# A change to a kernel

A Trainium2 kernel in raw Bass. Each change is traced through the code before it is run; then its result is given, and at the end why.

## The inputs

From the reference program:

~~~python
kernel_name = 'mk_seq_preln_d1_jaxref_r4_0fe826'
_drawn_inputs = setup_inputs
def setup_inputs(seed: int=0):
    np.random.seed(seed)
    _w = jnp.asarray
    def _L0_attn_setup():
        import jax, jax.numpy as jnp
        import numpy as np
        N_HEADS = 16
        key = jax.random.key(seed)
        ks = jax.random.split(key, 6)
        B, C, E = (2, 512, 256)
        s = 1.0 / np.sqrt(E)
        return {'x': jax.random.normal(ks[0], (B, C, E), jnp.float32), 'Wq': jax.random.normal(ks[1], (E, E), jnp.float32) * s, 'Wk': jax.random.normal(ks[2], (E, E), jnp.float32) * s, 'Wv': jax.random.normal(ks[3], (E, E), jnp.float32) * s, 'Wo': jax.random.normal(ks[4], (E, E), jnp.float32) * s, 'bo': jnp.zeros((E,), jnp.float32)}
    _L0_attn_in = _L0_attn_setup()
    def _L0_ffn_setup():
        import jax, jax.numpy as jnp
        import numpy as np
        BLOCK_SIZE = 32
        FP6_E2M3_MAX = 7.5
        def _build_fp6_e2m3_grid():
            vals = set()
            for bits in range(64):
                s = bits >> 5 & 1
                e = bits >> 3 & 3
                m = bits & 7
                v = m / 8.0 if e == 0 else (1.0 + m / 8.0) * 2.0 ** (e - 1)
                vals.add(-v if s else v)
            return np.array(sorted(vals), dtype=np.float32)
        _GRID = jnp.asarray(_build_fp6_e2m3_grid())
        def _nearest_on_grid(x, grid):
            idx = jnp.clip(jnp.searchsorted(grid, x), 0, grid.shape[0] - 1)
            idx_lo = jnp.maximum(idx - 1, 0)
            v_hi = grid[idx]
            v_lo = grid[idx_lo]
            return jnp.where(jnp.abs(x - v_lo) <= jnp.abs(x - v_hi), v_lo, v_hi)
        def _mx_quantize(t, eps=1e-30):
            rows, K = t.shape
            blocks = t.reshape(rows, K // BLOCK_SIZE, BLOCK_SIZE)
            scales = jnp.maximum(jnp.max(jnp.abs(blocks), axis=-1) / FP6_E2M3_MAX, eps)
            q = _nearest_on_grid(blocks / scales[..., None], _GRID)
            return (q, scales)
        key = jax.random.key(seed)
        k1, k2, k3 = jax.random.split(key, 3)
        x = jax.random.normal(k1, (8, 2048, 256), dtype=jnp.float32)
        weight = jax.random.normal(k2, (256, 256), dtype=jnp.float32) * 0.02
        bias = jax.random.normal(k3, (256,), dtype=jnp.float32) * 0.02
        return {'x': x, 'weight': weight, 'bias': bias}
    _L0_ffn_in = _L0_ffn_setup()
    _d = {'L0_attn_x': _L0_attn_in['x'], 'L0_attn_Wq': _L0_attn_in['Wq'], 'L0_attn_Wk': _L0_attn_in['Wk'], 'L0_attn_Wv': _L0_attn_in['Wv'], 'L0_attn_Wo': _L0_attn_in['Wo'], 'L0_attn_bo': _L0_attn_in['bo'], 'L0_ffn_weight': _L0_ffn_in['weight'], 'L0_ffn_bias': _L0_ffn_in['bias']}
    _x0 = _d['L0_attn_x']
    _d['L0_attn_x'] = jax.random.normal(jax.random.fold_in(jax.random.key(seed), 1), (4, 2048, 256), dtype=_x0.dtype)
    del _x0
    return _d
def setup_inputs(seed=0):
    import zlib
    import numpy as np
    out = dict(_drawn_inputs(seed))
    spreads = {'L0_attn_bo': (0.0, 0.1)}
    factors = {'L0_ffn_bias': 2.938}
    for name, (base, spread) in spreads.items():
        noise = np.random.default_rng([zlib.crc32(name.encode()), seed]).standard_normal(out[name].shape)
        drawn = base * np.exp(spread * noise) if base else spread * noise
        out[name] = jnp.asarray(drawn.astype(out[name].dtype))
    for name, factor in factors.items():
        out[name] = (out[name] * factor).astype(out[name].dtype)
    return out
~~~

## The kernel

This version passes the check below. Parts that the changes do not touch are left out, as marked.

~~~python
import concourse.bass as bass
from concourse import mybir
from contextlib import ExitStack
F32 = mybir.dt.float32
BF16 = mybir.dt.bfloat16
I32 = mybir.dt.int32
ALU = mybir.AluOpType
ACT = mybir.ActivationFunctionType
AX = mybir.AxisListType
P = 128
B, C, E = 4, 2048, 256
H, D = 16, 16
HG = 4
NG = B * H // HG
CHUNK = 512
NCH = B * C // CHUNK
TILES = CHUNK // P
QC = C // CHUNK
KB = C // P
EH = E // P
LEVELS = 3
ROWS = 6 * D
VW = D + 1
# ... lines 24 to 26 left out
LOWEST = -3e38
# ... lines 28 to 32 left out
QC_ORDER = list(range(QC - 1, 1, -1)) + [0, 1]
def key_blocks(qc):
    diagonal, full = [TILES * qc + j for j in range(TILES)], list(range(TILES * qc))
# ... lines 36 to 39 left out
    return mixed + full
STEPS = [(qc, kb) for qc in QC_ORDER for kb in key_blocks(qc)]
NS = len(STEPS)
STARTS = [s for s in range(NS) if s == 0 or STEPS[s][0] != STEPS[s - 1][0]]
ENDS = [s - 1 for s in STARTS[1:]] + [NS - 1]
DIAGONAL = [s for s, (qc, kb) in enumerate(STEPS) if kb >= TILES * qc]
# ... lines 46 to 68 stand in the diff
    return CHUNK - max(kb - TILES * qc, 0) * P
def piece_width(n4):
    t, c = PIECES[n4 // HG]
# ... lines 72 to 78 stand in the diff
    for s in range(len(room)):
        limit = sum(room[:s + 1]) / sum(room) * sum(cost)
        mine = []
        while n4 < NP * HG and done + cost[n4] / 2 <= limit and room[s]:
            mine.append(n4)
            done += cost[n4]
            n4 += 1
        at.append(mine)
    assert n4 == NP * HG
# ... lines 88 to 94 stand in the diff
def layer_kernel(nc, x, wq, wk, wv, wo, bo, wf, bf, out):
    qk_scratch = nc.dram_tensor("qk_scratch", [2, LEVELS, E, B * C], BF16, kind="Internal").ap()
    v_scratch = nc.dram_tensor("v_scratch", [B, QC, H // HG, P, TILES * HG * VW], F32, kind="Internal").ap()
    ctx_scratch = nc.dram_tensor("ctx_scratch", [B, QC, H // HG, P, TILES * HG * D], F32, kind="Internal").ap()
    x_dram = x.rearrange("b (n j p) e -> (b n) p j e", p=P, j=TILES)
    out_dram = out.rearrange("b (n j p) e -> (b n) p j e", p=P, j=TILES)
    with ExitStack() as stack:
        def sbuf(name, shape, dt=F32):
            return stack.enter_context(nc.sbuf_tensor(name, [P] + shape, dt))
        def sem(name):
            return stack.enter_context(nc.semaphore(name))
        ident = sbuf("ident", [P])
        identb = sbuf("identb", [P], BF16)
        maskb = sbuf("maskb", [P], BF16)
        zerob = sbuf("zerob", [CHUNK], BF16)
        eps = sbuf("eps", [1])
        w_q = sbuf("w_q", [EH, E])
        w_k = sbuf("w_k", [EH, E])
        w_v = sbuf("w_v", [EH, E])
        w_o = sbuf("w_o", [EH, E])
        w_f = sbuf("w_f", [EH, E])
        w_fT = sbuf("w_fT", [EH, E])
        bias_o = sbuf("bias_o", [E])
        bias_f = sbuf("bias_f", [E])
        ones_row = sbuf("ones_row", [P])
        x_in = [sbuf(f"x_in{u}", [TILES, E]) for u in range(2)]
        stats = sbuf("stats", [TILES, 6])
        moments = sbuf("moments", [TILES, 2])
        deviation = sbuf("deviation", [TILES])
        inv_dev = sbuf("inv_dev", [TILES])
        ARENA = 16 * 1024
        arena = sbuf("arena", [ARENA])
        taken = [0]
        def view(n):
            a = taken[0]
            taken[0] += n
            assert taken[0] <= ARENA
            return arena[:, a:a + n]
        xn = [view(TILES * E).rearrange("p (j e) -> p j e", j=TILES) for u in range(2)]
        xnT = [view(EH * CHUNK).rearrange("p (e n) -> p e n", e=EH) for u in range(2)]
        rest = [view(CHUNK) for m in range(4)]
        parts = [[view(LEVELS * CHUNK // 2).bitcast(BF16).rearrange("p (l n) -> p l n", l=LEVELS)
                  for m in range(4)] for u in range(2)]
# ... lines 138 to 153 stand in the diff
        taken[0] = 0
        ctx_in = [view(TILES * E).rearrange("p (j e) -> p j e", j=TILES) for u in range(2)]
        ctxT = view(EH * CHUNK).rearrange("p (e n) -> p e n", e=EH)
        xdT = view(EH * CHUNK).rearrange("p (e n) -> p e n", e=EH)
        x_mid = [view(TILES * E).rearrange("p (j e) -> p j e", j=TILES) for u in range(2)]
# ... lines 159 to 164 left out
        y_out = [probs[u][:, 0:TILES * E // CHUNK, :].rearrange("p a (j e) -> p (a j) e", e=E) for u in range(2)]
        NB = TILES * E // BLOCK
        HALF = TILES * E // 2
        block_max = sbuf("block_max", [NB])
        block_scale = [sbuf(f"block_scale{u}", [NB]) for u in range(2)]
        inv_scale = sbuf("inv_scale", [NB])
        psum = stack.enter_context(nc.psum_tensor("psum", [P, 8, CHUNK], F32))
        bank = [psum[:, i, :] for i in range(8)]
        acc_bank, turn_bank = bank[ACC_BANK], bank[TURN_BANK]
        turned_x, proj_bank, v_bank = psum[:, 0:2, :], bank[2:4], bank[4]
        turned_ctx, turned_xd, attn_pair, ffn_pair = psum[:, 0:2, :], psum[:, 2:4, :], psum[:, 4:6, :], bank[6:8]
# ... lines 176 to 179 left out
        vchain = sem("vchain")
# ... lines 181 to 196 left out
        kq_loaded = [[sem(f"kq_loaded{u}_{c}") for c in range(QC)] for u in range(2)]
        v_loaded = [sem(f"v_loaded{u}") for u in range(2)]
        row_loaded = [sem(f"row_loaded{u}") for u in range(2)]
# ... lines 200 to 202 left out
        piece_used = sem("piece_used")
        neg_ready = sem("neg_ready")
        rows_turned = sem("rows_turned")
        rows_ready = sem("rows_ready")
        scores_ready = sem("scores_ready")
# ... lines 208 to 212 left out
        ctx_ready = sem("ctx_ready")
# ... lines 214 to 223 left out
        dev2_ready = sem("dev2_ready")
# ... lines 225 to 245 left out
        def done(eng, semaphore, value):
            eng.wait_ge(semaphore, value + unit[semaphore.name])
        def wait_alone(eng, semaphore, value):
            eng.wait_ge(semaphore, value)
            eng.sem_inc(waits_passed, 1)
        def done_alone(eng, semaphore, value):
            wait_alone(eng, semaphore, value + unit[semaphore.name])
        def chunk_steps(eng, step, deep, loop_end=NCH):
            first = (deep - 1) + (deep - 1) % 2
# ... lines 255 to 261 left out
        def before_first(g):
            return isinstance(g, int) and g < 0
        def first_use(chunk):
            return isinstance(chunk[1], int) and chunk[1] == 0
        def steps(eng, step, finish):
# ... lines 267 to 272 left out
            half = NG // 2 - 1
            for p in range(TURN_LAG, NS + TURN_LAG):
                step(2 * half, half, 0, p, 1)
            for p in range(TURN_LAG, NS):
                step(2 * half + 1, half, 1, p, 0)
            finish(NG - 1)
        def groups(eng, body):
            with eng.Fori(0, NG // 2 - 1) as i:
                body(i * 2, i, 0, False, False)
                body(i * 2 + 1, i, 1, False, False)
            i = NG // 2 - 1
# ... lines 284 to 286 left out
        def _(sp):
            for semaphore, n in started:
                sp.sem_inc(semaphore, n)
            def load_weights():
                for w_sb, w in ((w_q, wq), (w_k, wk), (w_v, wv), (w_o, wo)):
                    sp.dma_start(w_sb[:, :, :], w.rearrange("(e p) n -> p e n", p=P)).then_inc(weights_loaded, 16)
                sp.dma_start(w_f[:, :, :], wf.rearrange("(e p) n -> p e n", p=P)).then_inc(weights_loaded, 16)
                sp.dma_start(bias_o[0:1, :], bo.rearrange("(a n) -> a n", a=1)).then_inc(weights_loaded, 16)
                sp.dma_start(bias_f[0:1, :], bf.rearrange("(a n) -> a n", a=1)).then_inc(weights_loaded, 16)
            K_STACK = ((0, 3, 0, 1), (3, 2, 0, 1), (5, 1, 0, 1))
            Q_STACK = ((0, 3, 0, 0), (3, 2, 1, 0), (5, 1, 2, 0))
            def load_rows(g, half, u, c):
                batch_tokens = (g // QC) * C + c * CHUNK
                head_row = (g % QC) * HG * D
                for which, rows, stack_ in ((0, q_rows, Q_STACK), (1, k_rows, K_STACK)):
                    for first, count, part, step in stack_:
# ... lines 303 to 311 stand in the diff
                             .rearrange("a c g p n -> (a g p) c n")).then_inc(v_loaded[u], 16)
            def first_rows(k):
                g, c = divmod(k - ROWS_STEP, QC)
                if g == 0 and c == 0:
                    for u in range(2):
                        done_alone(sp, qk_stored[u], 64 * QC // 2)
                        done_alone(sp, v_stored[u], 16 * QC // 2)
                if 0 <= g < 2:
                    load_rows(g, 0, g, QC - 1 - c)
                    if c == QC - 1:
                        load_values(g, g)
            def load_store(new, middle, old):
                if new:
                    n, half, u = new
                    if not first_use(new):
                        wait_alone(sp, xn_ready, n - 1)
                    sp.dma_start(x_in[u][:, :, :], x_dram[bass.ds(n, 1), :, :, :].rearrange("a p j e -> (a p) j e")
                                 ).then_inc(x_loaded[u], 16)
                    if isinstance(n, int) and n == 0:
                        load_weights()
                if old:
                    n, half, u = old
                    for m in range(4):
                        wait_alone(sp, low_ready, n * 4 + m + 1)
                        sp.dma_start(
                            qk_scratch[m // 2, :, (m % 2) * P:(m % 2 + 1) * P, bass.ds(n * CHUNK, CHUNK)]
                            .rearrange("l p n -> p l n"), parts[u][m]).then_inc(qk_stored[u], 16)
                    wait_alone(sp, v_copied, n * 2 + 2)
                    sp.dma_start(
                        v_scratch.rearrange("b c g p n -> (b c) p g n")[bass.ds(n, 1), :, :, :]
                        .rearrange("a p g n -> (a p) g n"),
# ... lines 343 to 359 stand in the diff
                    for v in range(2):
                        done_alone(sp, ctx_stored[v], 16 * NG * QC // 2)
                if not first_use(new):
                    wait_alone(sp, ctx_turned, n - 1)
                for g in range(H // HG):
                    src = ctx_scratch.rearrange("b c g p n -> (b c) g p n")[bass.ds(n, 1), g, :, :]
                    sp.dma_start(ctx_in[u][:, :, g * HG * D:(g + 1) * HG * D],
                                 src.rearrange("a p (j n) -> (a p) j n", j=TILES)).then_inc(ctx_loaded[u], 16)
                if not first_use(new):
                    wait_alone(sp, mid_x_ready, n - 1)
                sp.dma_start(x_in[u][:, :, :], x_dram[bass.ds(n, 1), :, :, :].rearrange("a p j e -> (a p) j e")
                             ).then_inc(x_again[u], 16)
            def feed(g, half, u, last_pair, last):
                def refill(c, step):
                    if not last_pair:
                        wait_alone(sp, scores_ready, (g * NS + step + 1) * HG)
                        load_rows(g + 2, half + 1, u, c)
                def store_ctx(j):
                    done_alone(sp, ctx_ready, g * QC + j + 1)
                    sp.dma_start(
# ... lines 380 to 394 stand in the diff
                    done_alone(sp, values_done, g * NS + NS + 1)
                    load_values(g + 2, u)
                if last:
                    for v in range(2):
                        done_alone(sp, ctx_stored[v], 16 * (NG * QC // 2 - 2))
                        load_c((v, 0, v))
                store_ctx(3)
            groups(sp, feed)
            def load_store_c(new, middle, old, oldest):
                if new and not first_use(new):
                    load_c(new)
                if oldest:
                    n, half, u = oldest
                    done_alone(sp, y_ready, n + 1)
                    sp.dma_start(out_dram[bass.ds(n, 1), :, :, :].rearrange("a p j e -> (a p) j e"), y_out[u]
                                 ).then_inc(y_stored[u], 16)
            chunk_steps(sp, load_store_c, 4)
            for u in range(2):
                done_alone(sp, y_stored[u], 16 * NCH // 2)
        @block.gpsimd
        def _(pool):
# ... lines 416 to 425 left out
            for u in range(2):
                nc.gpsimd.memset(k_rows[u][ROWS:ROWS + LEVELS, :, :], 1.0).then_inc(one_rows_ready, 1)
                pool.wait_ge(one_rows_ready, u + 1)
            def low_parts(new, old):
                if old:
                    n, half, u = old
                    for m in range(4):
                        pool.wait_ge(mid_ready, n * 4 + m + 1)
                        nc.gpsimd.tensor_tensor(out=parts[u][m][:, 2, :], in0=rest[m], in1=parts[u][m][:, 1, :],
                                                op=ALU.subtract).then_inc(low_ready, 1)
            chunk_steps(pool, low_parts, 2)
            def mask(g, half, u, last_pair, last):
                for d, s in enumerate(DIAGONAL):
                    qc, kb = STEPS[s]
                    j = kb - TILES * qc
                    wait_alone(pool, probs_ready, (g * NS + s) * HG + HG)
# ... lines 442 to 448 left out
            def elementwise(new, middle, old):
                if middle:
# ... lines 451 to 457 left out
                    for a in range(2):
# ... lines 459 to 461 left out
                        nc.gpsimd.tensor_tensor(
# ... lines 463 to 465 left out
                            .broadcast_to([P, NB // 2, BLOCK]), op=ALU.mult).then_inc(xd_ready, 1)
            chunk_steps(pool, elementwise, 3)
        @block.scalar
        def _(act):
# ... lines 470 to 517 left out
            def stage_b(g, half, u, p, more):
                group, s, parity = (g, p, u) if p < NS else (g + 1, p - NS, 1 - u)
                kind = parity if more > 1 or (p < NS and more) else LAST_GROUP
                a = CHUNK - step_width(s)
                done(act, values_done, group * NS + s - NPROBS + 2)
                for h in range(HG):
                    n = s * HG + h
                    act.wait_ge(scores_ready, group * NS * HG + n + 1)
                    nc.scalar.activation(probs[s % NPROBS][:, h, a:CHUNK],
                                         bank[ring_bank(SCORE_BANKS, kind, n)][:, a:CHUNK],
                                         ACT.Exp, scale=SCALE).then_inc(probs_ready, 1)
                for j, end in enumerate(ENDS):
                    if p == end + COPY_LAG and not before_first(g):
                        copy_acc(g * QC + j, g * NS + end + 1)
            steps(act, stage_b, lambda g: copy_acc(g * QC + QC - 1, g * NS + NS))
            def stage_c(new, middle, old):
# ... lines 534 to 538 left out
                if old:
                    n, half, u = old
                    act.wait_ge(xd_turned, n + 1)
                    done(act, ffn_ready, n)
# ... lines 543 to 545 left out
                    act.wait_ge(var2_ready, n + 1)
                    nc.scalar.activation(deviation[:, :], moments[:, :, 1], ACT.Sqrt, bias=eps[:, 0:1]
                                         ).then_inc(dev2_ready, 1)
            chunk_steps(act, stage_c, 3)
        @block.vector
        def _(dve):
# ... lines 552 to 558 stand in the diff
            def link(instruction):
                links[0] += 1
                instruction.then_inc(weights_chain, 1)
                dve.wait_ge(weights_chain, links[0])
            def chained(base, per, order):
                count = [0]
                def link_(instruction):
                    count[0] += 1
                    assert count[0] <= per
                    instruction.then_inc(vchain, 1)
                    dve.wait_ge(vchain, base + order * per + count[0])
                return link_
            def quantise(t, lo, hi, amax, scale, inv, blocks, link, link_hi):
                t3 = t.rearrange("p (a b) -> p a b", b=BLOCK)
                link(nc.vector.tensor_reduce(amax, t3, AX.X, ALU.max, apply_absolute_value=True))
                link(nc.vector.tensor_scalar(scale, amax, 1.0 / FP6_MAX, MIN_SCALE, ALU.mult, ALU.max))
                link(nc.vector.reciprocal(inv, scale))
                link(nc.vector.tensor_tensor(out=t3, in0=t3, in1=inv[:, :, None].broadcast_to([P, blocks, BLOCK]),
                                             op=ALU.mult))
                link(nc.vector.tensor_scalar(lo.bitcast(I32), t.bitcast(I32), EXPONENT, None, ALU.bitwise_and))
                link_hi(nc.vector.tensor_scalar(hi, lo, 1.0, ROUND + 0.125, ALU.max, ALU.mult))
                link(nc.vector.tensor_scalar(lo, lo, 1.0, ROUND, ALU.max, ALU.mult))
# ... lines 581 to 586 left out
            def round_weights():
                for total, shift in ((w_even, w_lo), (w_odd, w_hi)):
                    link(nc.vector.tensor_tensor(out=total, in0=wf_flat, in1=shift, op=ALU.add))
                    link(nc.vector.tensor_tensor(out=total, in0=total, in1=shift, op=ALU.subtract))
                link(nc.vector.tensor_tensor(out=w_even, in0=w_even, in1=w_odd, op=ALU.min))
                nc.vector.tensor_tensor(out=wf_flat.rearrange("p (a b) -> p a b", b=BLOCK),
                                        in0=w_even.rearrange("p (a b) -> p a b", b=BLOCK),
                                        in1=block_scale[0][:, 0:WB][:, :, None].broadcast_to([P, WB, BLOCK]),
                                        op=ALU.mult).then_inc(wf_ready, 1)
            def copy_turned_weights():
                dve.wait_ge(wf_turned, 1)
                nc.vector.tensor_copy(w_fT[:, :, :], bank[MAX_BANKS[-1]].rearrange("p (e n) -> p e n", e=EH)
                                      ).then_inc(wfT_ready, 1)
            def take_piece(group, u, n4):
                t, c = PIECES[n4 // HG]
# ... lines 602 to 608 stand in the diff
            def stage_a(new, old):
                def left(m):
                    n, half, u = old
                    dve.wait_ge(high_ready, n * 4 + m + 1)
                    if not (isinstance(n, int) and n == 0):
                        dve.wait_ge(low_ready, n * 4 + m - 3)
                    nc.vector.tensor_tensor(out=rest[m], in0=proj_bank[m % 2], in1=parts[u][m][:, 0, :],
                                            op=ALU.subtract).then_inc(rest_ready, 1)
                if new:
                    n, half, u = new
                    link_ = chained(base_a, PER_A, n)
                    dve.wait_ge(x_loaded[u], half * 16 + 16)
                    for j in range(TILES):
                        ins = nc.vector.bn_stats(stats[:, j, :], x_in[u][:, j, :])
                    link_(ins)
                    dve.sem_inc(waits_passed, 1)
                    for j in range(TILES):
                        ins = nc.vector.bn_aggr(moments[:, j, :], stats[:, j, :])
                    ins.then_inc(var_ready, 1)
                k = new[0] if new else NCH
                pieces = FIRST_PIECES_AT[k] if isinstance(k, int) else []
                def take(slot):
                    for n4 in share(pieces, slot, SLOTS):
                        take_piece(0, 0, n4)
                if isinstance(k, int) and k == PIECES_STEP:
# ... lines 634 to 638 left out
                if new:
                    dve.wait_ge(dev_ready, n + 1)
                    link_(nc.vector.reciprocal(inv_dev[:, :], deviation[:, :]))
                    if not first_use(new):
                        dve.wait_ge(xn_turned, n - 1)
                    for j in range(TILES):
                        ins = nc.vector.tensor_scalar(xn[u][:, j, :], x_in[u][:, j, :], moments[:, j, 0:1],
                                                      inv_dev[:, j:j + 1], ALU.subtract, ALU.mult)
                    ins.then_inc(xn_ready, 1)
# ... lines 648 to 651 left out
                    take(2 + m)
                if isinstance(k, int) and k == WEIGHTS_STEP:
                    scale_weights()
                if isinstance(k, int) and k == WEIGHTS_STEP + 1:
                    round_weights()
# ... lines 657 to 683 stand in the diff
                nc.vector.reciprocal(inv_den[:, :, :], turned[:, :, :, D]).then_inc(den_inverted, 1)
                dve.wait_ge(den_inverted, g * QC + j + 1)
                done(dve, ctx_stored[j % 2], (g * (QC // 2) + j // 2) * 16)
                nc.vector.tensor_tensor(out=ctx_out[j % 2][:, :, :, :], in0=turned[:, :, :, 0:D],
# ... lines 688 to 710 stand in the diff
                    link_ = chained(base_c, PER_C, n)
                    def link_hi(instruction):
                        instruction.then_inc(round_ready, 1)
                        dve.wait_ge(round_ready, n + 1)
                    dve.wait_ge(x_again[u], half * 16 + 16)
                    dve.wait_ge(attn_ready, n + 1)
                    if not first_use(middle):
                        done(dve, y_ready, n - 1)
# ... lines 719 to 721 left out
                    for j in range(TILES):
                        ins = nc.vector.bn_stats(stats[:, j, :], x_mid[u][:, j, :])
                    ins.then_inc(mid_x_ready, 1)
                    wait_alone(dve, mid_x_ready, n + 1)
                    for j in range(TILES):
                        ins = nc.vector.bn_aggr(moments[:, j, :], stats[:, j, :])
                    ins.then_inc(var2_ready, 1)
                    dve.wait_ge(dev2_ready, n + 1)
                    link_(nc.vector.reciprocal(inv_dev[:, :], deviation[:, :]))
                    if not first_use(middle):
                        dve.wait_ge(xd_ready, n * 2 - 2)
                    for j in range(TILES):
                        ins = nc.vector.tensor_scalar(xn2[u][:, j * E:(j + 1) * E], x_mid[u][:, j, :],
                                                      moments[:, j, 0:1], inv_dev[:, j:j + 1],
                                                      ALU.subtract, ALU.mult)
                    link_(ins)
                    quantise(xn2[u], lo_round, hi_round[u], block_max[:, :], block_scale[u][:, :],
                             inv_scale[:, :], NB, link_, link_hi)
                    link_(nc.vector.tensor_tensor(out=even_sum[u], in0=xn2[u], in1=lo_round, op=ALU.add))
                    nc.vector.tensor_tensor(out=even_sum[u], in0=even_sum[u], in1=lo_round, op=ALU.subtract
                                            ).then_inc(even_ready, 1)
                if old:
                    n, half, u = old
                    done(dve, ffn_ready, n + 1)
                    done(dve, y_stored[u], half * 16)
# ... lines 747 to 759 left out
        def _(pe):
# ... lines 761 to 763 left out
            def max_piece(group, u, n4, wait_bank=True):
                t, c = PIECES[n4 // HG]
                h = n4 % HG
                diagonal = c == t // TILES
                width = piece_width(n4)
# ... lines 769 to 775 stand in the diff
                    ins = nc.tensor.matmul(dst[:, width - P:width], identb[:, :], maskb[:, :],
                                           start=False, stop=True)
                ins.then_inc(piece_ready, 1)
            def turn_weights():
                pe.wait_ge(wf_ready, 1)
                for o in range(EH):
                    for e in range(EH):
                        ins = nc.tensor.transpose(bank[MAX_BANKS[-1]][:, e * E + o * P:e * E + (o + 1) * P],
                                                  w_f[:, o, e * P:(e + 1) * P], ident[:, :])
                ins.then_inc(wf_turned, 1)
            def stage_a(new, old):
                k = new[0] if new else NCH
                pieces = FIRST_PIECES_AT[k] if isinstance(k, int) else []
                def make(slot):
                    for n4 in share(pieces, slot, SLOTS):
                        if first_of_chunk(n4):
                            pe.wait_ge(kq_loaded[0][PIECES[n4 // HG][1]], KQ_DMAS * 16)
                        if n4 == RING - 1:
                            pe.wait_ge(wfT_ready, 1)
                        max_piece(0, 0, n4, wait_bank=False)
                def project(m):
                    n, half, u = old
                    if not (isinstance(n, int) and n == 0 and m < 2):
                        pe.wait_ge(rest_ready, n * 4 + m - 1)
                    w = (w_q, w_k)[m // 2]
                    for e in range(EH):
                        ins = nc.tensor.matmul(proj_bank[m % 2], w[:, e, (m % 2) * P:(m % 2 + 1) * P],
                                               xnT[u][:, e, :], start=(e == 0), stop=(e == EH - 1))
                    ins.then_inc(proj_ready, 1)
                def project_v(j2):
# ... lines 806 to 808 left out
                    for j in range(2):
                        for e in range(EH):
                            t = 2 * j2 + j
                            ins = nc.tensor.matmul(v_bank[:, j * E:(j + 1) * E],
                                                   xnT[u][:, e, t * P:(t + 1) * P], w_v[:, e, :],
                                                   start=(e == 0), stop=(e == EH - 1))
                    ins.then_inc(v_ready, 1)
                if old:
                    pe.wait_ge(xnT_ready, old[0] + 1)
                    project(0)
                    if isinstance(k, int) and k == PIECES_STEP:
# ... lines 820 to 829 left out
                if new:
                    n, half, u = new
                    pe.wait_ge(xn_ready, n + 1)
                    for e in range(EH):
                        for j in range(TILES):
                            ins = nc.tensor.transpose(turned_x[:, e, j * P:(j + 1) * P],
                                                      xn[u][:, j, e * P:(e + 1) * P], ident[:, :])
                    ins.then_inc(xn_turned, 1)
                if old:
                    project_v(1)
                    make(5)
            chunk_steps(pe, stage_a, 2, ROWS_STEP)
            pe.wait_ge(xnT_ready, NCH)
            pe.wait_ge(rest_ready, 4 * NCH)
# ... lines 844 to 852 stand in the diff
            def head_scores(g, u, s, h, kind):
# ... lines 854 to 864 stand in the diff
                a = max(kb - TILES * qc, 0) * P
                if s in DIAGONAL:
                    pe.wait_ge(probs_masked, g * len(DIAGONAL) + DIAGONAL.index(s) + 1)
                else:
                    pe.wait_ge(probs_ready, (g * NS + s) * HG + HG)
                if s in STARTS:
                    done(pe, acc_copied, g * QC + STARTS.index(s))
                for h in range(HG):
                    ins = nc.tensor.matmul(psum[32 * h:32 * h + VW, ACC_BANK, a:CHUNK],
                                           v_in[u][:, kb, h * VW:(h + 1) * VW], probs[s % NPROBS][:, h, a:CHUNK],
                                           start=(s in STARTS), stop=(s in ENDS))
                ins.then_inc(values_done, 1)
            def turn_acc(cc):
                done(pe, acc_copied, cc + 1)
                done(pe, ctx_ready, cc)
                for j in range(TILES):
# ... lines 881 to 899 stand in the diff
                    elif more:
# ... lines 901 to 915 stand in the diff
                    values(g + 1, 1 - u, p - 1 - NS)
                elif not before_first(g):
                    values(g, u, p - 1)
            def finish(g):
                values(g, g % 2, NS - 1)
                turn_acc(g * QC + QC - 1)
            steps(pe, stage_b, finish)
            pe.wait_ge(probs_ready, HG * NG * NS)
            def linear(banks, xT, w, bias):
                for a in range(2):
                    nc.tensor.matmul(banks[a], ones_row[0:1, :], bias[0:1, None, :].broadcast_to([1, 2, E]),
                                     start=True, stop=False)
                    for j in range(2):
                        for e in range(EH):
                            t = 2 * a + j
                            ins = nc.tensor.matmul(banks[a][:, j * E:(j + 1) * E], xT[:, e, t * P:(t + 1) * P],
                                                   w[:, e, :], start=False, stop=(j == 1 and e == EH - 1))
                return ins
            def stage_c(new, middle, old):
                if new:
                    n, half, u = new
                    pe.wait_ge(ctx_loaded[u], half * 64 + 64)
                    for e in range(EH):
                        for j in range(TILES):
                            ins = nc.tensor.transpose(turned_ctx[:, e, j * P:(j + 1) * P],
                                                      ctx_in[u][:, j, e * P:(e + 1) * P], ident[:, :])
                    ins.then_inc(ctx_turned, 1)
                if old:
                    n, half, u = old
                    done(pe, xdT_ready, n)
                    for a in range(2):
                        pe.wait_ge(xd_ready, n * 2 + a + 1)
                        for e in range(EH):
                            for j in (2 * a, 2 * a + 1):
                                ins = nc.tensor.transpose(turned_xd[:, e, j * P:(j + 1) * P],
                                                          xd[u][:, j, e * P:(e + 1) * P], ident[:, :])
                    ins.then_inc(xd_turned, 1)
# ... lines 953 to 983 left out
~~~

## The check

Each version is built for the chip and then run in the instruction-level simulator with its race detector on. The run must end, and the outputs must be finite and agree with the reference within bounds. A version can fail by a data race, a semaphore race, a deadlock, NaN or inf, wrong values, a read of memory that it has not written, or a refusal by the build. The simulator fills memory that was never written with NaN and refuses most reads of bytes that still belong to an earlier tile. The race detector takes semaphore waits and drains, with what follows from them, as order. Queue order serves between TensorE's matmuls and transposes, except in the row-tile case below; on another engine it does not order a compute instruction's write after an earlier compute instruction's read, whatever the distance. It also counts as data races, when nothing orders them, two engines on one PSUM bank and 32-partition quadrant, reads included; two matmuls from different row tiles of one tiling mode into one bank and quadrant; and two Pool instructions in which different Q7 cores both read or both write the same 16 partitions, the cores being counted from each operand's start partition. A wait on an engine's compute instruction covers its earlier compute instructions. Most reads of SBUF or PSUM bytes last written under another tensor's name are refused, padding included.

## Change 1, to the kernel above

~~~diff
--- before.py
+++ after.py
@@ -46,23 +46,28 @@
 NPROBS = 4
 COPY_LAG = 2
 TURN_LAG = 4
-PIECES = [(t, c) for c in reversed(range(QC)) for t in range(TILES * c, KB)]
+LATE, EARLY = 0, 1
+HALF_TILES = KB // 2
+HALF_OF = [EARLY if t < HALF_TILES else LATE for t in range(KB)]
+PIECES = [(t, c) for part in (LATE, EARLY) for c in reversed(range(QC)) for t in range(TILES * c, KB)
+          if HALF_OF[t] == part]
 NP = len(PIECES)
+NP_LATE = sum(HALF_OF[t] == LATE for t, c in PIECES) * HG
 KQ_DMAS = 12
-MAX_FIRST, MAX_LAST = 0, 35
-MAX_ROWS_STEP = 36
 RING = 3
 SCORE_BANKS, ACC_BANK, TURN_BANK, MAX_BANKS = [0, 1, 2], 3, 4, [5, 6, 7]
 LAST_GROUP = 2
-LAST_BANKS = SCORE_BANKS[1:] + SCORE_BANKS[:1] + MAX_BANKS
+LAST_FIRST = (TURN_LAG + 1) * HG
+LAST_BANKS = SCORE_BANKS + MAX_BANKS
 def ring_bank(banks, kind, n):
-    return LAST_BANKS[n % len(LAST_BANKS)] if kind == LAST_GROUP else banks[(n + kind) % RING]
+    if kind == LAST_GROUP and n >= LAST_FIRST:
+        return LAST_BANKS[(n - LAST_FIRST) % len(LAST_BANKS)]
+    return banks[(n + kind % 2) % RING] if kind != LAST_GROUP else banks[(n + 1) % RING]
 def heads_before(kind, n, heads):
-    size = len(LAST_BANKS) if kind == LAST_GROUP else RING
-    if n >= size:
-        return n - size + 1
-    if kind:
-        return min(n - RING + 1, 0)
+    if kind == LAST_GROUP and n >= LAST_FIRST + len(LAST_BANKS):
+        return n - len(LAST_BANKS) + 1
+    if kind or n >= RING:
+        return n - RING + 1
     return max(m - heads + 1 for m in range(heads) if (m + 1) % RING in range(n + 1))
 def step_width(s):
     qc, kb = STEPS[s]
@@ -72,7 +77,7 @@
     return CHUNK if c < t // TILES else (t % TILES + 1) * P
 def first_of_chunk(n4):
     t, c = PIECES[n4 // HG]
-    return n4 % HG == 0 and t == TILES * c
+    return n4 % HG == 0 and t == max(TILES * c, HALF_TILES)
 def spread_pieces(room):
     cost = [piece_width(n4) + 64 for n4 in range(NP * HG)]
     at, done, n4 = [], 0, 0
@@ -88,7 +93,11 @@
     return at
 def share(pieces, slot, slots):
     return pieces[slot * len(pieces) // slots:(slot + 1) * len(pieces) // slots]
-PIECES_AT = spread_pieces([step_width(s) if MAX_FIRST <= s <= MAX_LAST else 0 for s in range(NS)])
+PIECES_AT = spread_pieces([step_width(p % NS) if p >= TURN_LAG else 0 for p in range(NS + TURN_LAG)])
+LATE_SPLIT = min(p for p in range(NS) if NP_LATE - 1 in PIECES_AT[p])
+LATE_TURN = LATE_SPLIT + 1
+EARLY_SPLIT, EARLY_TURN = TURN_LAG, TURN_LAG + 1
+assert LATE_TURN < NS - 2
 ROWS_STEP, WEIGHTS_STEP, PIECES_STEP = QC + 2, QC + 2, QC + 4
 FIRST_PIECES_AT = spread_pieces([int(k >= PIECES_STEP) for k in range(NCH + 1)])
 SLOTS = 6
@@ -138,16 +147,16 @@
         v_out = [view(H // HG * TILES * HG * VW).rearrange("p (g j h d) -> p g j h d", g=H // HG, j=TILES, h=HG)
                  for u in range(2)]
         k_rows = [sbuf(f"k_rows{u}", [HG, C], BF16) for u in range(2)]
-        q_rows = [sbuf(f"q_rows{u}", [HG, C], BF16) for u in range(2)]
+        q_rows = [sbuf(f"q_rows{u}", [2, HG, C // 2], BF16) for u in range(2)]
         v_in = [sbuf(f"v_in{u}", [KB, HG * VW]) for u in range(2)]
         probs = [sbuf(f"probs{u}", [HG, CHUNK]) for u in range(2)]
         probs += [arena[:, ARENA - k * HG * CHUNK:ARENA - (k - 1) * HG * CHUNK]
                   .rearrange("p (h n) -> p h n", h=HG) for k in (1, 2)]
         acc_sb = sbuf("acc_sb", [CHUNK])
-        max_parts = sbuf("max_parts", [HG, KB, QC])
-        maxima = sbuf("maxima", [HG * KB])
-        neg_rest = sbuf("neg_rest", [HG * KB])
-        neg_max = sbuf("neg_max", [LEVELS, HG * KB], BF16)
+        max_parts = sbuf("max_parts", [2, HG, HALF_TILES, QC])
+        maxima = sbuf("maxima", [2, HG * HALF_TILES])
+        neg_rest = sbuf("neg_rest", [2, HG * HALF_TILES])
+        neg_max = sbuf("neg_max", [LEVELS, 2, HG * HALF_TILES], BF16)
         max_rows = sbuf("max_rows", [2, P], BF16)
         inv_den = sbuf("inv_den", [TILES, HG])
         ctx_out = [sbuf(f"ctx_out{u}", [TILES, HG, D]) for u in range(2)]
@@ -303,9 +312,13 @@
                         for r in range(count):
                             src = qk_scratch[which, part + step * r, bass.ds(head_row, HG * D),
                                              bass.ds(batch_tokens, CHUNK)]
+                            dst = rows[u][(first + r) * D:(first + r + 1) * D]
+                            if which == 0:
+                                dst = dst[:, 1 - c // 2, :, (c % 2) * CHUNK:(c % 2 + 1) * CHUNK]
+                            else:
+                                dst = dst[:, :, c * CHUNK:(c + 1) * CHUNK]
                             sp.dma_start(
-                                rows[u][(first + r) * D:(first + r + 1) * D, :, c * CHUNK:(c + 1) * CHUNK],
-                                src.rearrange("(h r) n -> r h n", h=HG)).then_inc(kq_loaded[u][c], 16)
+                                dst, src.rearrange("(h r) n -> r h n", h=HG)).then_inc(kq_loaded[u][c], 16)
             def load_values(g, u):
                 sp.dma_start(v_in[u][:, :, :].rearrange("p (c j) d -> p c (j d)", c=QC),
                              v_scratch[bass.ds(g // QC, 1), :, bass.ds(g % QC, 1), :, :]
@@ -343,17 +356,18 @@
                         v_out[u].rearrange("p g j h d -> p g (j h d)")).then_inc(v_stored[u], 16)
                 if new and isinstance(new[0], int):
                     first_rows(new[0])
-            def load_max_rows(u):
+            def load_max_rows(u, part):
                 for l in range(LEVELS):
-                    src = max_rows[(l % 2) * 64:(l % 2) * 64 + HG * KB, l // 2, :]
-                    sp.dma_start(q_rows[u][ROWS + l:ROWS + l + 1, :, :].rearrange("o h (t n) -> o (h t) n", n=P),
+                    first = (l % 2) * 2 * HG * HALF_TILES + part * HG * HALF_TILES
+                    src = max_rows[first:first + HG * HALF_TILES, l // 2, :]
+                    sp.dma_start(q_rows[u][ROWS + l:ROWS + l + 1, part, :, :].rearrange("o h (t n) -> o (h t) n", n=P),
                                  src).then_inc(row_loaded[u], 16)
             chunk_steps(sp, load_store, 3, ROWS_STEP)
             for u in range(2):
                 done_alone(sp, qk_stored[u], 64 * NCH // 2)
                 done_alone(sp, v_stored[u], 16 * NCH // 2)
             wait_alone(sp, rows_ready, 1)
-            load_max_rows(0)
+            load_max_rows(0, LATE)
             def load_c(new):
                 n, half, u = new
                 if isinstance(n, int) and n == 2:
@@ -380,15 +394,17 @@
                         ctx_scratch[bass.ds(g // QC, 1), QC_ORDER[j], bass.ds(g % QC, 1), :, :]
                         .rearrange("a g p n -> (a g p) n"),
                         ctx_out[j % 2][:, :, :, :].rearrange("p j h d -> p (j h d)")).then_inc(ctx_stored[j % 2], 16)
+                wait_alone(sp, rows_ready, 2 * g + 2)
+                load_max_rows(u, EARLY)
                 refill(3, ENDS[0])
                 store_ctx(0)
                 refill(2, ENDS[1])
                 store_ctx(1)
+                if not last:
+                    wait_alone(sp, rows_ready, 2 * g + 3)
+                    wait_alone(sp, scores_ready, g * NS * HG + 1)
+                    load_max_rows(1 - u, LATE)
                 store_ctx(2)
-                if not last:
-                    wait_alone(sp, rows_ready, g + 2)
-                    wait_alone(sp, scores_ready, g * NS * HG + 1)
-                    load_max_rows(1 - u)
                 refill(1, ENDS[3])
                 refill(0, ENDS[3])
                 if not last_pair:
@@ -552,7 +568,8 @@
             nc.vector.memset(eps[:, :], EPS)
             for u in range(2):
                 nc.vector.memset(v_out[u][:, :, :, :, D:VW], 1.0)
-            nc.vector.memset(max_parts[:, :, :, :], LOWEST)
+            nc.vector.memset(max_parts[:, :, :, :, :], LOWEST)
+            nc.vector.memset(neg_max[:, :, :, :], 0.0)
             nc.vector.memset(zerob[:, :], 0.0)
             nc.vector.memset(ones_row[0:1, :], 1.0).then_inc(ones_ready, 1)
             links = [0]
@@ -602,7 +619,7 @@
                 h = n4 % HG
                 width = piece_width(n4)
                 dve.wait_ge(piece_ready, group * (NP * HG) + n4 + 1)
-                return nc.vector.tensor_reduce(max_parts[:, h, t, c:c + 1], bank[ring_bank(MAX_BANKS, u, n4)][:, 0:width], AX.X,
+                return nc.vector.tensor_reduce(max_parts[:, HALF_OF[t], h, t % HALF_TILES, c:c + 1], bank[ring_bank(MAX_BANKS, u, n4)][:, 0:width], AX.X,
                                                ALU.max).then_inc(piece_used, 1)
             PER_A = 2
             base_a = 0
@@ -657,27 +674,29 @@
             chunk_steps(dve, stage_a, 2, ROWS_STEP)
             PER_B = 4
             base_b = base_a + PER_A * NCH
-            def split_maxima(group):
-                link_ = chained(base_b, PER_B, group)
-                dve.wait_ge(piece_used, group * (NP * HG) + NP * HG)
-                link_(nc.vector.tensor_reduce(maxima[:, :], max_parts[:, :, :, :].rearrange("p h t c -> p (h t) c"),
+            def split_maxima(group, part):
+                link_ = chained(base_b, PER_B, group * 2 + part)
+                dve.wait_ge(piece_used, group * (NP * HG) + (NP_LATE if part == LATE else NP * HG))
+                link_(nc.vector.tensor_reduce(maxima[:, part, :],
+                                              max_parts[:, part, :, :, :].rearrange("p h t c -> p (h t) c"),
                                               AX.X, ALU.max))
-                dve.wait_ge(rows_turned, group)
-                link_(nc.vector.tensor_scalar(neg_max[:, 0, :], maxima[:, :], -1.0, None, ALU.mult))
-                link_(nc.vector.scalar_tensor_tensor(out=neg_rest[:, :], in0=maxima[:, :], scalar=-1.0,
-                                                     in1=neg_max[:, 0, :], op0=ALU.mult, op1=ALU.subtract))
-                link_(nc.vector.tensor_copy(neg_max[:, 1, :], neg_rest[:, :]))
-                nc.vector.tensor_tensor(out=neg_max[:, 2, :], in0=neg_rest[:, :], in1=neg_max[:, 1, :],
-                                        op=ALU.subtract).then_inc(neg_ready, 1)
-            def copy_rows(group, loaded):
-                dve.wait_ge(rows_turned, group + 1)
+                if not (isinstance(group, int) and group == 0 and part == LATE):
+                    dve.wait_ge(rows_turned, group * 2 + part)
+                link_(nc.vector.tensor_scalar(neg_max[:, 0, part, :], maxima[:, part, :], -1.0, None, ALU.mult))
+                link_(nc.vector.scalar_tensor_tensor(out=neg_rest[:, part, :], in0=maxima[:, part, :], scalar=-1.0,
+                                                     in1=neg_max[:, 0, part, :], op0=ALU.mult, op1=ALU.subtract))
+                link_(nc.vector.tensor_copy(neg_max[:, 1, part, :], neg_rest[:, part, :]))
+                nc.vector.tensor_tensor(out=neg_max[:, 2, part, :], in0=neg_rest[:, part, :],
+                                        in1=neg_max[:, 1, part, :], op=ALU.subtract).then_inc(neg_ready, 1)
+            def copy_rows(group, part, loaded):
+                dve.wait_ge(rows_turned, group * 2 + part + 1)
                 if loaded is not None:
                     dve.wait_ge(*loaded)
                 nc.vector.tensor_copy(max_rows[:, 0, :], turn_bank.bitcast(BF16)[:, 0:P])
                 nc.vector.tensor_copy(max_rows[0:HG * KB, 1, :],
                                       psum[0:HG * KB, TURN_BANK, :].bitcast(BF16)[:, P:2 * P]).then_inc(rows_ready, 1)
-            split_maxima(0)
-            copy_rows(0, None)
+            split_maxima(0, LATE)
+            copy_rows(0, LATE, None)
             def normalise(g, j):
                 turned = turn_bank.rearrange("p (j h d) -> p j h d", j=TILES, h=HG)
                 done(dve, acc_turned, g * QC + j + 1)
@@ -688,23 +707,23 @@
                                         in1=inv_den[:, :, :, None].broadcast_to([P, TILES, HG, D]),
                                         op=ALU.mult).then_inc(ctx_ready, 1)
             def stage_b(g, half, u, p, more):
-                if p < NS and more >= 1:
+                if more and not before_first(g):
                     for n4 in PIECES_AT[p]:
                         take_piece(g + 1, 1 - u, n4)
-                elif p >= NS and more >= 2:
-                    for n4 in PIECES_AT[p - NS]:
-                        take_piece(g + 2, u, n4)
                 for j, end in enumerate(ENDS):
                     if p == end + TURN_LAG and not before_first(g):
                         normalise(g, j)
-                if more >= 1:
-                    if p == MAX_LAST:
-                        split_maxima(g + 1)
-                    if p == MAX_ROWS_STEP:
-                        copy_rows(g + 1, (row_loaded[u], half * 48 + 48))
+                if p == EARLY_SPLIT:
+                    split_maxima(g, EARLY)
+                if p == EARLY_TURN:
+                    copy_rows(g, EARLY, (row_loaded[u], half * 96 + 48))
+                if more and p == LATE_SPLIT:
+                    split_maxima(g + 1, LATE)
+                if more and p == LATE_TURN:
+                    copy_rows(g + 1, LATE, (row_loaded[u], half * 96 + 96))
             steps(dve, stage_b, lambda g: normalise(g, QC - 1))
             PER_C = 9
-            base_c = base_b + PER_B * NG
+            base_c = base_b + PER_B * 2 * NG
             def stage_c(new, middle, old):
                 if middle:
                     n, half, u = middle
@@ -769,7 +788,7 @@
                 if wait_bank or n4 >= RING:
                     pe.wait_ge(piece_used, group * (NP * HG) + heads_before(u, n4, NP * HG))
                 dst = bank[ring_bank(MAX_BANKS, u, n4)]
-                ins = nc.tensor.matmul(dst[:, 0:width], q_rows[u][0:ROWS, h, t * P:(t + 1) * P],
+                ins = nc.tensor.matmul(dst[:, 0:width], q_rows[u][0:ROWS, HALF_OF[t], h, t % HALF_TILES * P:(t % HALF_TILES + 1) * P],
                                        k_rows[u][0:ROWS, h, c * CHUNK:c * CHUNK + width],
                                        start=True, stop=not diagonal)
                 if diagonal:
@@ -844,9 +863,9 @@
             pe.wait_ge(v_copied, 2 * NCH)
             nc.tensor.matmul(acc_bank, zerob[:, 0:P], zerob[:, :], start=True, stop=True
                              ).then_inc(values_done, 1)
-            def turn_maxima(group):
-                pe.wait_ge(neg_ready, group + 1)
-                flat = neg_max[:, :, :].rearrange("p l n -> p (l n)")
+            def turn_maxima(group, part):
+                pe.wait_ge(neg_ready, group * 2 + part + 1)
+                flat = neg_max[:, :, :, :].rearrange("p l f n -> p (l f n)")
                 nc.tensor.transpose(turn_bank.bitcast(BF16)[:, 0:P], flat[:, 0:P], identb[:, :])
                 nc.tensor.transpose(psum[0:HG * KB, TURN_BANK, :].bitcast(BF16)[:, P:2 * P], flat[:, P:P + HG * KB],
                                     identb[:, :]).then_inc(rows_turned, 1)
@@ -854,11 +873,13 @@
                 qc, kb = STEPS[s]
                 a = CHUNK - step_width(s)
                 n = s * HG + h
+                if kind == LAST_GROUP and n == LAST_FIRST + RING:
+                    pe.wait_ge(piece_used, NG * NP * HG)
                 if not isinstance(g, int) or g * NS * HG + n >= RING:
                     pe.wait_ge(probs_ready, g * NS * HG + heads_before(kind, n, NS * HG))
                 nc.tensor.matmul(bank[ring_bank(SCORE_BANKS, kind, n)][:, a:CHUNK],
                                  k_rows[u][0:ROWS + LEVELS, h, kb * P:(kb + 1) * P],
-                                 q_rows[u][0:ROWS + LEVELS, h, qc * CHUNK + a:(qc + 1) * CHUNK],
+                                 q_rows[u][0:ROWS + LEVELS, 1 - qc // 2, h, qc % 2 * CHUNK + a:(qc % 2 + 1) * CHUNK],
                                  start=True, stop=True).then_inc(scores_ready, 1)
             def values(g, u, s):
                 qc, kb = STEPS[s]
@@ -881,19 +902,17 @@
                     ins = nc.tensor.transpose(turn_bank[:, j * P:(j + 1) * P], acc_sb[:, j * P:(j + 1) * P],
                                               ident[:, :])
                 ins.then_inc(acc_turned, 1)
-            turn_maxima(0)
+            turn_maxima(0, LATE)
             pe.wait_ge(row_loaded[0], 48)
             pe.wait_ge(one_rows_ready, 2)
             for h in range(HG):
                 head_scores(0, 0, 0, h, 0)
             def stage_b(g, half, u, p, more):
+                if p + 1 == STARTS[2]:
+                    pe.wait_ge(row_loaded[u], half * 96 + 96)
                 if p + 1 == NS and more:
-                    pe.wait_ge(row_loaded[1 - u], (half + u) * 48 + 48)
-                pieces, ahead, parity, loads = [], g + 1, 1 - u, half + u + 1
-                if p < NS and more >= 1:
-                    pieces = PIECES_AT[p]
-                elif p >= NS and more >= 2:
-                    pieces, ahead, parity, loads = PIECES_AT[p - NS], g + 2, u, half + 2
+                    pe.wait_ge(row_loaded[1 - u], (half + u) * 96 + 48)
+                pieces = PIECES_AT[p] if more and not before_first(g) else []
                 for h in range(HG):
                     if p + 1 < NS:
                         head_scores(g, u, p + 1, h, u if more else LAST_GROUP)
@@ -901,15 +920,18 @@
                         head_scores(g + 1, 1 - u, p + 1 - NS, h, 1 - u if more > 1 else LAST_GROUP)
                     for n4 in share(pieces, h, HG):
                         if first_of_chunk(n4):
-                            pe.wait_ge(kq_loaded[parity][PIECES[n4 // HG][1]], loads * KQ_DMAS * 16)
-                        max_piece(ahead, parity, n4)
+                            pe.wait_ge(kq_loaded[1 - u][PIECES[n4 // HG][1]], (half + u + 1) * (KQ_DMAS * 16))
+                        max_piece(g + 1, 1 - u, n4)
                 for j, end in enumerate(ENDS):
                     if p == end + TURN_LAG and not before_first(g):
-                        pe.wait_ge(rows_ready, g + 2 if p > MAX_ROWS_STEP else g + 1)
+                        pe.wait_ge(rows_ready, 2 * g + 2 + (1 if more and p > LATE_TURN else 0))
                         turn_acc(g * QC + j)
-                if p == MAX_ROWS_STEP and more:
+                if p == EARLY_TURN:
+                    done(pe, ctx_ready, g * QC)
+                    turn_maxima(g, EARLY)
+                if more and p == LATE_TURN:
                     done(pe, ctx_ready, g * QC + sum(end + TURN_LAG <= p for end in ENDS))
-                    turn_maxima(g + 1)
+                    turn_maxima(g + 1, LATE)
                 if p - 1 >= NS:
                     if p - 1 == NS:
                         pe.wait_ge(v_loaded[1 - u], (half + u) * 16 + 16)
~~~

### Trace

1. Hunks in order.
- Constants: PIECES is reordered LATE (t≥8) then EARLY; LAST_FIRST, LAST_BANKS, ring_bank and heads_before change.
- first_of_chunk now tests `t == max(TILES * c, HALF_TILES)`.
- PIECES_AT spans p 0..43; LATE_SPLIT, LATE_TURN, EARLY_SPLIT and EARLY_TURN are new.
- q_rows, max_parts, maxima, neg_rest and neg_max gain a half index.
- SP: load_rows destination, load_max_rows(u, part), feed order and rows_ready counts.
- DVE: memsets, take_piece index, split_maxima and copy_rows per half, base_c.
- PE: max_piece and head_scores operands, turn_maxima per half, row_loaded and rows_ready counts.

2. Sizes by hand. QC_ORDER is 3,2,0,1, so NS=16+12+4+8=40, STARTS=0,16,28,32, ENDS=15,27,31,39. LATE pieces: c=3 has 4, c=2, c=1 and c=0 have 8 each, 28 in all. EARLY: c=1 has 4, c=0 has 8. NP=40, NP*HG=160, NP_LATE=112. first_of_chunk fires at t=12,8,8,8, each the first piece of its c. An EARLY query tile t=4..7 needs chunk 1, t=0..3 chunk 0; both were already waited for in the LATE part.

3. Where does LATE_SPLIT fall? Per-head costs are 14592 late of 19968, about 0.731. Widths total 17408, so the target is about 12721 after p=4. Steps 0..3 lie between 1280 and 2048 wide (their exact order is left out), which puts the split near p=31..34. LATE_TURN is then below 38 and the assert holds. Room is nonzero only from p=4, and PIECES_AT has 44 entries for p up to 43.

4. Does the half layout agree everywhere? load_rows writes half `1 - c // 2` at `(c % 2) * CHUNK`. Tile 12 is LATE, t%8=4, column 512: the same place. head_scores uses `1 - qc // 2` and `qc % 2 * CHUNK`. neg_max flattens to l*64+part*32+h*8+t%8; load_max_rows takes `(l % 2) * 64 + part * 32`, 32 rows, with l=2 in slot 1 of partitions 0..63. Each destination is 32×128 elements of one row. The two indices chained on rows[u] give [16,4,512], matching the source.

5. Is any new byte read unwritten? The first transposes read all of neg_max while only LATE is computed; `nc.vector.memset(neg_max[:, :, :, :], 0.0)` fills EARLY first. The q_rows EARLY maximum rows are first read at step 28; `if p + 1 == STARTS[2]` waits for row_loaded at half*96+96.

6. row_loaded counts. Each half load is three DMAs, 48. For group g the LATE load makes half*96+48, EARLY +96. PE waits for LATE of g+1 at `(half + u) * 96 + 48`: for g=0 that is 48 on u=1, for g=1 it is 144 on u=0, group 2's. Can EARLY increments fill the +48 wait? EARLY is issued after rows_ready 2g+2, and the copy behind that count already waited for +48. The intermediate count is clean.

7. max_rows reuse. copy_rows(g, EARLY) waits for half*96+48, so the LATE DMAs have read it; copy_rows(g+1, LATE) waits for half*96+96, so the EARLY DMAs have.

8. The turn bank. rows_ready runs (0,L)=1, (0,E)=2, (1,L)=3. turn_acc comes at p=19,31,35,43. It asks 2g+2, plus 1 only for `p > LATE_TURN`; at p equal to LATE_TURN turn_acc precedes turn_maxima on PE, and normalise precedes copy_rows on DVE. EARLY_TURN waits for ctx_ready through group g-1, and p=43 of g-1 already waited for 2g+1. For g=0, neg_ready 2 follows copy_rows(0, LATE) in DVE order, and that wait covers the earlier instruction. So no transposition overwrites an unread bank.

9. neg_max reuse: split_maxima waits for `rows_turned, group * 2 + part`, exactly the number of earlier turns; (0,L) needs none. Four links per half fit PER_B=4 and orders 2*group+part are consecutive. base_c adds 4*2*16=128, equal to the increments made. The Trainium skill's VectorE page warns that DRAIN does not protect a same-engine read-after-write; each link and the piece_used wait supply that order here. The unlinked last subtract is covered by the next half's first link before its buffers are rewritten.

10. max_parts: at p=4 DVE takes LATE pieces of g+1 (part 0), then reduces part 1 of g. LATE is reduced near p=33 after n4=111; writes to that half resume in the next group, past the link's wait.

11. Last group's score banks. Group 15, n=0..19 uses `(n + 1) % RING`; n=17,18,19 occupy banks 0,1,2. n=20,21,22 take LAST_BANKS 0,1,2 and wait for n-2 exps, covering n=17,18,19 exactly. n=23 enters bank 5 after piece_used 2560, which is every piece. n=26 returns to bank 0 and waits for 21 exps, covering n=20. At the start n=0 uses bank 1, last used by n=157 of group 14 (kind 0), and waits for 158 exps. ACT's kind also becomes LAST_GROUP at p≥NS with more=1, so reads match writes. Heads-before for kind 0 after kind 1: n=0 waits for 159, covering n=158 in bank 0.

12. Overwriting of rows. Group g's pieces are all issued by p=43 of g-1, so refill(3) after step 15 of g leaves no piece reader behind it. LATE maximum rows of 1-u wait for the first score of g, hence all of g-1. EARLY rows of u wait for rows_ready 2g+2, through rows_turned after group g-2's scores on PE.

13. Can SP's new order block? feed(g) begins once ctx 3 of g-1 is made (p=43); rows 2g+2 arrives at p=5. Rows 2g+3 near p=33 needs pieces of g+1, whose chunks feed(g-1) loaded. PE's waits at p=27 and p=39 follow. DVE's copy at p=5 needs a LATE load that PE already awaited. PE at p=5 makes its pieces before turning, and DVE takes them before copying. No cycle appears; the last group skips only LATE.

14. Prologue: pieces of g=-1 are suppressed by before_first, group 0 having been made in stage_a. c=1 is first used at n4=48 and c=0 at n4=80, near k=10 and k=12, against loads at k=8 and k=9. The outer loop lines of steps are left out; the printed final loops start at p=4, which EARLY_SPLIT requires.

15. Weighing: no fault was found. The riskiest new access is PE's rewrite of the turn bank at p=5, closed by `done(pe, ctx_ready, g * QC)` with the preceding rows_ready wait. Next is the bank switch at n=20..26, closed by heads_before and the piece_used wait. The forecast is a pass.

Verdict before the run: it passes the check (chance of passing: 85 in 100).

### Result

The version passed the check.

## Why change 1 passed

A near version failed with a data race:

~~~text
RaceCondition: Single-core race (core 0)
READ(inv_dev) without proper synchronization with prior op WRITE(inv_dev) which is DVE instruction #3215, but this READ is only synchronized with DVE instructions through #3214.
Prior Instruction I-7160 : DVE Reciprocal wait:S[dev2_ready]>=1 out=[dt.float32@inv_dev_set:[[4, 128], [1, 4]]] in=[dt.float32@deviation_set:[[4, 128], [1, 4]]]  update:S[vchain]++1
[cut]
~~~

From that version to this one:

~~~diff
--- before.py
+++ after.py
@@ -724,5 +724,5 @@
             steps(dve, stage_b, lambda g: normalise(g, QC - 1))
             PER_C = 9
-            base_c = base_b + PER_B * NG
+            base_c = base_b + PER_B * 2 * NG
             def stage_c(new, middle, old):
                 if middle:
~~~

The place that broke in the near version is the count on `vchain`, which three phases share. Each link waits for `base + order * per + count[0]`, so a base must equal all increments made before it. With NG=16 and NCH=16, phase A adds 2·16=32. `split_maxima` now runs twice per group with four links each, adding 4·2·16=128. So `base_c = base_b + PER_B * 2 * NG` is 160, the true count, and the first link of `stage_c` waits for 161, which only its own reciprocal can supply.

In the near version, `base_c = base_b + PER_B * NG` gives 96. That link waits for 97 while `vchain` already holds 160, and every later link is likewise 64 short, so none waits. The message shows it: the write is the reciprocal of `deviation` into `inv_dev`, with `vchain` raised by one, and the read is ordered only through #3214, one short of #3215. The cut message does not print the reader; likely it is the `tensor_scalar` that takes `inv_dev[:, j:j + 1]`.

The deciding rule, that VectorE queue order does not protect a read after a write, comes from the message. The Trainium skill's VectorE page agrees: it reports a `[P,1]` statistic read stale as the next operation's scalar operand when no semaphore stands between.

On a chip. No chip run of this version is shown, and a pass in the simulator leaves that open.

The trace in hindsight. The forecast was right. Step 9 decided it: "base_c adds 4*2*16=128, equal to the increments made" recounts correctly, and the same step names the read-after-write hazard that the links close. The closing step ranked the turn bank and the score-bank switch as riskiest instead; the near run shows that `base_c` was a place where this change could break.

Step 3 has one number that is slightly high: "so the target is about 12721". `done + cost[n4] / 2 <= limit` places the last LATE head at (57792+288)/79872 of 17408, about 12658, the costs being summed over all four heads. The assert's conclusion stands. That step also rests on the left-out body of `key_blocks`, and step 14 on left-out lines of `steps`.

The pass settles the doubts about deadlock and turn-bank order in the simulator only.

To carry over. When a change multiplies how often a chained phase increments a shared semaphore, recount the base of every later phase: a base left too low lets its waits pass at once and removes same-engine ordering.
